# A change to a kernel

A Trainium2 kernel in raw Bass. Each change is traced through the code before it is run; then its result is given, and at the end why.

## The inputs

From the reference program:

~~~python
kernel_name = 'mk_flamingo_gated_d2_seqx_r8_3b1b01'
~~~

The reference program's inputs, by name, type and shape:

~~~text
x: float32 [16, 64, 512]
ctx_4096: float32 [16, 64, 512]
pos_BxS2: int32 [16, 64]
mask_BxSxS2_ik0: int32 [16, 64, 64]
mask_BxSxS2_ff0: float32 [16, 64, 64]
g_xattn: float32 [2]
g_ffn: float32 [2]
L0_xattn_Wq: float32 [512, 4096]
L0_xattn_Wk: float32 [512, 1024]
L0_xattn_Wv: float32 [512, 1024]
L0_xattn_Wo: float32 [4096, 512]
L0_ffn_A: float32 [8, 16, 512]
L0_ffn_B: float32 [8, 512, 16]
L0_ffn_Wr: float32 [8, 512]
L0_ffn_br: float32 [8]
L1_xattn_wq: float32 [512, 4096]
L1_xattn_wk: float32 [512, 1024]
L1_xattn_wv: float32 [512, 1024]
L1_xattn_wo: float32 [4096, 512]
L1_ffn_gate_t: int32 [1792, 512]
L1_ffn_up_t: int32 [1792, 512]
L1_ffn_down_t: int32 [512, 1792]
L1_ffn_gate_s: float32 [1792]
L1_ffn_up_s: float32 [1792]
L1_ffn_down_s: float32 [512]
~~~

## The kernel

This version passes the check below. Parts that the changes do not touch are left out, as marked.

~~~python
from contextlib import ExitStack
import concourse.bass as bass
from concourse import mybir
P = 128
F32 = mybir.dt.float32
F32R = mybir.dt.float32r
I32 = mybir.dt.int32
U8 = mybir.dt.uint8
ALU = mybir.AluOpType
ACT = mybir.ActivationFunctionType
AX_X = mybir.AxisListType.X
BATCH, SEQ, DM = 16, 64, 512
TOK = BATCH * SEQ
NT = TOK // P
KC = DM // P
HALF = TOK // 2
D = 128
NG, HPG = 8, 4
SCALE = float(D) ** -0.5
MAX_POS = 512
# ... lines 21 to 29 left out
class Group:
    def __init__(self, added, register=None, least=1):
        self.added, self.register, self.least = added, register, least
    def __add__(self, n):
        return Group(self.added + n, self.register, self.least)
    def within(self, first, end):
        return self.register is not None or first <= self.added < end
    def number(self, per_group, c):
        c += self.added * per_group
        return c if self.register is None else self.register * per_group + c
    def count(self, per_group, c):
        assert self.register is None or (self.least + self.added) * per_group + c > 0
        return self.number(per_group, c)
# ... lines 43 to 61 left out
UNITS = [u for t in STEPS for u in PROJ[t]]
# ... lines 63 to 82 left out
class Norm:
    def __init__(self, nc, sems, m, name, x_res, xn_parts, ring, banks, ident):
        self.nc, self.x_res, self.xn_parts, self.ring, self.banks, self.ident = nc, x_res, xn_parts, ring, banks, ident
# ... lines 86 to 90 left out
    def vector_stats(self, dve, t, low=None):
        self.nc.vector.bn_stats(self.stats[:, t % 2, :], self.x_res[:, t, :]).then_inc(self.stats_done, 1)
        if low is not None and low >= 0:
# ... lines 94 to 99 left out
    def vector_variance(self, dve, t):
        dve.wait_ge(self.aggr_done, t + 1)
        self.nc.vector.tensor_scalar(self.var_eps[:, t:t + 1], self.mv[:, t, 1:2], EPS, None, ALU.add).then_inc(self.eps_done, 1)
# ... lines 103 to 106 left out
    def pool_rstd(self, pool, t):
        pool.wait_ge(self.eps_done, 2 * t + 2)
        self.nc.gpsimd.tensor_tensor(self.rstd[:, t:t + 1], self.var_eps[:, t:t + 1], self.power[:, t:t + 1], ALU.pow).then_inc(self.rstd_ready, 1)
        pool.wait_ge(self.rstd_ready, 2 * t + 1)
        self.nc.gpsimd.tensor_tensor(self.shift[:, t:t + 1], self.minus_mean[:, t:t + 1], self.rstd[:, t:t + 1], ALU.mult).then_inc(self.rstd_ready, 1)
    def scalar_apply(self, act, t):
# ... lines 113 to 115 left out
        self.nc.scalar.activation(self.ring[:, t % 2, :], self.x_res[:, t, :], ACT.Identity, bias=self.shift[:, t:t + 1],
# ... lines 117 to 125 left out
    def scalar_high(self, act, t):
        act.wait_ge(self.tr_done, t + 1)
        self.nc.scalar.activation(self.xn_parts[0][:, :, t * P:(t + 1) * P], by_chunk(self.banks[t % len(self.banks)][:]),
                                  ACT.Copy).then_inc(self.hi, 1)
# ... lines 130 to 133 left out
class Weights:
# ... lines 135 to 144 left out
    def source(self, which, g, layer):
        if g.register is None:
            layer = g.added // NG
        return self.arrays[layer][which], g + -NG * layer
    def load_wq(self, sp, g, h, layer):
        w, i = self.source(0, g, layer)
# ... lines 151 to 153 left out
    def load_wk(self, sp, g, layer):
        w, i = self.source(1, g, layer)
        wait_count(sp, self.wk_lo, g, 1, 0)
        sp.dma_start(self.wk_raw[:], w.rearrange("(c p) n -> p c n", p=P)[:, :, bass.ds(i.number(D, 0), D)]).then_inc(self.wk_loaded, 16)
    def load_wv(self, sp, g, layer):
        w, i = self.source(2, g, layer)
        wait_count(sp, self.wv_lo, g, 1, 0)
        sp.dma_start(self.wv_raw[:], w.rearrange("(c p) n -> p c n", p=P)[:, :, bass.ds(i.number(D, 0), D)]).then_inc(self.wv_loaded, 16)
    def load_wo(self, sp, g, layer):
        w, i = self.source(3, g, layer)
# ... lines 164 to 166 left out
    def high_wq(self, act, g, h):
        wait_count(act, self.wq_loaded[h % 2], g, 32, 16 * (h // 2) + 16)
        self.nc.scalar.activation(self.wq[0][:, h], self.wq_raw[:, h % 2], ACT.Copy).then_inc(self.wq_hi, 1)
    def high_wk(self, act, g):
        wait_count(act, self.wk_loaded, g, 16, 16)
        self.nc.scalar.activation(self.wk[0][:], self.wk_raw[:], ACT.Copy).then_inc(self.wk_hi, 1)
    def high_wv(self, act, g):
        wait_count(act, self.wv_loaded, g, 16, 16)
        self.nc.scalar.activation(self.wv[0][:], self.wv_raw[:], ACT.Copy).then_inc(self.wv_hi, 1)
    def high_wo(self, act, g):
        wait_count(act, self.wo_loaded, g, 16, 16)
        for h in (0, 2, 1, 3):
            self.nc.scalar.activation(self.wo[0][:, h], self.wo_raw[:, h], ACT.Copy).then_inc(self.wo_hi, 1)
# ... lines 180 to 188 left out
    def low_wo_pool(self, pool, g):
        for i, h in enumerate((0, 1)):
            wait_count(pool, self.wo_hi, g, HPG, 2 * i + 1)
            self.nc.gpsimd.tensor_tensor(self.wo[1][:, h], self.wo_raw[:, h], self.wo[0][:, h].bitcast(F32), ALU.subtract).then_inc(self.wo_lo_pool, 1)
    def low_wo_vector(self, dve, g):
        for i, h in enumerate((2, 3)):
            wait_count(dve, self.wo_hi, g, HPG, 2 * i + 2)
            self.nc.vector.tensor_tensor(self.wo[1][:, h], self.wo_raw[:, h], self.wo[0][:, h].bitcast(F32), ALU.subtract).then_inc(self.wo_lo_dve, 1)
def load_phase(nc, sems, w, ctx_in, x_in, pos_in, tab_in, tab1_in, gx_in, gf_in, mask_in, x_res, ctx_parts, xn_parts, tables, rope1,
               x_mask, hidden, shown, gates, ident):
    with ExitStack() as c:
# ... lines 200 to 207 left out
        rowid = m.sb("rowid", [P, MAX_POS // P])
        onehot = m.sb("onehot", [P, MAX_POS // P, TOK], F32R)
        tab = m.sb("tab", [P, MAX_POS // P, 2, D])
        tab_parts = m.parts("tab", [P, MAX_POS // P, 2, D])
        gate_raw = m.sb("gate_raw", [P, 4])
        tr = [m.bank(f"ld_tr{i}") for i in range(3)]
        norm = Norm(nc, sems, m, "n0_", x_res, xn_parts, ring, [m.bank(f"ld_nt{i}") for i in range(3)], ident)
        tb = [m.bank(f"ld_tb{i}") for i in range(2)]
        x_loaded = [sems(f"ld_x{t}") for t in range(NT)]
        ctx_loaded = [sems(f"ld_ctx{t}") for t in range(NT)]
        pos_loaded, tab_loaded, rope_loaded, gate_loaded, mask_loaded = (sems("ld_" + n) for n in ("pos", "tab", "rope", "gate", "mask"))
        ident_zero, ident_ready, rowid_ready = (sems("ld_" + n) for n in ("id0", "id1", "rowid"))
        ctx_tr, ctx_hi, ctx_lo = (sems("ld_" + n) for n in ("ctx_tr", "ctx_hi", "ctx_lo"))
        tab_hi_ready, tab_lo_ready, pos_step, onehot_ready, tab_mm, tab_out, gate_done, mask_done = (
            sems("ld_" + n) for n in ("tab_hi", "tab_lo", "pos_step", "onehot", "tab_mm", "tab_out", "gates", "mask_done"))
        first = Group(0)
        block = c.enter_context(nc.Block())
        @block.sync
        def _(sp):
            sp.dma_start(pos_i[:], pos_in).then_inc(pos_loaded, 16)
            for t in range(NT):
                sp.dma_start(x_res[:, t, :], x_in[t * P:(t + 1) * P, :]).then_inc(x_loaded[t], 16)
                if t >= 2:
# ... lines 231 to 237 stand in the diff
            w.load_wk(sp, first, 0)
            w.load_wv(sp, first, 0)
            for half in range(2):
                sp.dma_start(x_mask[half * SEQ:(half + 1) * SEQ].bitcast(I32), mask_in.rearrange("b q k -> q b k")).then_inc(mask_loaded, 16)
            w.load_wo(sp, first, 0)
            w.load_wq(sp, first, 2, 0)
            sp.dma_start(rope1[:], tab1_in).then_inc(rope_loaded, 16)
            sp.wait_ge(rope_loaded, 16)
        @block.scalar
        def _(act):
            def table_out(n):
                act.wait_ge(tab_mm, n + 1)
                nc.scalar.activation(tables[:, n // 2, n % 2 * HALF:(n % 2 + 1) * HALF], tb[n % 2][:], ACT.Copy).then_inc(tab_out, 1)
            for t in range(2):
                act.dma_start(ctx_nat[:, t % CTX_SLOTS, :], ctx_in[t * P:(t + 1) * P, :]).then_inc(ctx_loaded[t], 16)
            act.dma_start(gate_raw[:, 0:2], gx_in).then_inc(gate_loaded, 16)
            act.dma_start(gate_raw[:, 2:4], gf_in).then_inc(gate_loaded, 16)
            norm.scalar_apply(act, 0)
            for t in range(NT + 2):
# ... lines 257 to 274 stand in the diff
        def _(pool):
            nc.gpsimd.memset(ident[:], 0.0).then_inc(ident_zero, 1)
            pool.wait_ge(ident_zero, 1)
            nc.gpsimd.affine_select(out=ident[:], in_=ident[:], compare_op=ALU.not_equal, fill=1.0, base=0,
                                    pattern=[[-1, P]], channel_multiplier=1).then_inc(ident_ready, 1)
            nc.gpsimd.iota(rowid_i[:], pattern=[[P, MAX_POS // P]], base=0, channel_multiplier=1).then_inc(rowid_ready, 1)
# ... lines 281 to 287 stand in the diff
        @block.vector
        def _(dve):
            def low_ctx(t):
                dve.wait_ge(ctx_hi, t + 1)
                nc.vector.tensor_tensor(ctx_parts[1][:, :, t * P:(t + 1) * P], by_chunk(tr[t % 3][:]),
                                        ctx_parts[0][:, :, t * P:(t + 1) * P].bitcast(F32), ALU.subtract).then_inc(ctx_lo, 1)
            dve.wait_ge(rowid_ready, 1)
            nc.vector.tensor_copy(rowid[:], rowid_i[:]).then_inc(pos_step, 1)
            dve.wait_ge(pos_loaded, 16)
            nc.vector.tensor_copy(posf[:], pos_i[:]).then_inc(pos_step, 1)
            dve.wait_ge(pos_step, 2)
            nc.vector.tensor_scalar(wrap, posf[:], 0.0, float(MAX_POS), ALU.is_lt, ALU.mult).then_inc(pos_step, 1)
            dve.wait_ge(x_loaded[0], 16)
            norm.vector_stats(dve, 0)
            dve.wait_ge(pos_step, 3)
            nc.vector.tensor_tensor(posf[:], posf[:], wrap, ALU.add).then_inc(pos_step, 1)
            dve.wait_ge(pos_step, 4)
            nc.vector.tensor_scalar(wrap, posf[:], 0.0, float(MAX_POS - 1), ALU.max, ALU.min).then_inc(pos_step, 1)
            dve.wait_ge(x_loaded[1], 16)
            norm.vector_stats(dve, 1)
            dve.wait_ge(pos_step, 5)
            for q in range(MAX_POS // P):
                nc.vector.tensor_scalar(onehot[:, q, :], wrap, rowid[:, q:q + 1], None, ALU.is_equal).then_inc(onehot_ready, 1)
            for t in range(NT + 2):
                if t < NT:
                    low_ctx(t)
                if t + 2 < NT:
                    dve.wait_ge(x_loaded[t + 2], 16)
                    norm.vector_stats(dve, t + 2, t - 2)
                else:
                    norm.vector_low(dve, t - 2)
            dve.wait_ge(mask_loaded, 32)
            nc.vector.tensor_scalar(hidden[:], x_mask[:].bitcast(I32), 0, None, ALU.is_equal).then_inc(mask_done, 1)
            nc.vector.tensor_scalar(shown[:], x_mask[:].bitcast(I32), 0, None, ALU.not_equal).then_inc(mask_done, 1)
        @block.tensor
        def _(pe):
            def rotary_table(pe, n):
                table, h = n // 2, n % 2
                if n == 0:
                    pe.wait_ge(onehot_ready, MAX_POS // P)
                    pe.wait_ge(tab_lo_ready, 1)
                if table:
                    pe.wait_ge(tab_out, h + 1)
                steps = [(q, part) for q in range(MAX_POS // P) for part in tab_parts]
                for i, (q, part) in enumerate(steps):
                    last = nc.tensor.matmul(tb[h][:], part[:, q, table, :], onehot[:, q, h * HALF:(h + 1) * HALF],
                                            start=(i == 0), stop=(i == len(steps) - 1))
                last.then_inc(tab_mm, 1)
            pe.wait_ge(ident_ready, 1)
            for t in range(NT + 2):
                if t < NT:
                    pe.wait_ge(ctx_loaded[t], 16)
                    if t >= 3:
                        pe.wait_ge(ctx_lo, t - 2)
                    for k in range(KC):
                        last = nc.tensor.transpose(tr[t % 3][:, k * P:(k + 1) * P], ctx_nat[:, t % CTX_SLOTS, k * P:(k + 1) * P], ident[:])
# ... lines 344 to 351 stand in the diff
            sem(n) for n in ("proj_done", "s_done", "t_done", "pv_done", "o_done"))
        self.rot_ready, self.sin_done, self.cos_done, self.rope_done, self.vT_ready, self.v_hi, self.v_lo = (
            sem(n) for n in ("rot_ready", "sin_done", "cos_done", "rope_done", "vT_ready", "v_hi", "v_lo"))
        self.s_read, self.s_masked, self.mx_ready, self.shifted, self.exp_ready, self.total_ready, self.inv_ready, self.prob_ready = (
            sem(n) for n in ("s_read", "s_masked", "mx_ready", "shifted", "exp_ready", "total_ready", "inv_ready", "prob_ready"))
        self.probT_hi, self.probT_lo, self.oT_hi, self.oT_lo, self.acc_done = (
            sem(n) for n in ("probT_hi", "probT_lo", "oT_hi", "oT_lo", "acc_done"))
class TernaryRange:
    DOWN, GATE, UP = range(3)
    GROUPS = NFP
    LOADS = {2: (DOWN, UP), 6: (GATE,)}
    LOOKS = {4: ((DOWN, 0),), 5: ((DOWN, 1), (UP, 0)), 7: ((UP, 1), (GATE, 0)), 0: ((GATE, 1),)}
    ORDER = sum(LOOKS.values(), ())
    PER_GROUP = len(ORDER)
    def __init__(self, nc, sem, first_group, places, largest, gate_in, up_in, down_in):
        self.nc, self.first_group, self.places, self.largest = nc, first_group, places, largest
        self.views = (down_in.rearrange("(c p) f -> p c f", p=P), gate_in.rearrange("(f p) d -> p f d", p=P), up_in.rearrange("(f p) d -> p f d", p=P))
        self.loaded = [sem(f"range_{n}_loaded") for n in ("down", "gate", "up")]
        self.looked, self.folded = sem("range_looked"), sem("range_folded")
    def due(self, g):
        return g.within(self.first_group, self.first_group + self.GROUPS)
    def load(self, sp, g, t):
        if t not in self.LOADS or not self.due(g):
            return
        n = g + -self.first_group
        pair = n + 1 if n.register is not None else Group((n.added + 1) % NFP)
# ... lines 378 to 388 left out
    def look(self, dve, g, t):
# ... lines 390 to 393 left out
        n = g + -self.first_group
# ... lines 395 to 402 left out
            self.nc.vector.tensor_tensor(self.largest[:, 0, :], self.largest[:, 0, :], self.largest[:, 1, :], ALU.max).then_inc(self.folded, 1)
    def setup(self, dve):
        self.nc.vector.memset(self.largest[:, 0, :], 0.0).then_inc(self.folded, 1)
def attention_phase(nc, sems, layer, w, sig, masks, cos, sin, gate, x_res, xn_parts, ctx_parts, prefetch, int_range, ident):
    first_group, end_group = layer * NG, (layer + 1) * NG
    with ExitStack() as c:
        m = Chip(nc, c)
        name = f"a{layer}_"
        qT = m.sb(name + "qT", [P, BATCH, HPG, SEQ])
        kT = m.sb(name + "kT", [P, BATCH, SEQ])
        vT = m.sb(name + "vT", [P, HALF])
        v = m.parts(name + "v", [P, NT, D])
        rot = m.sb(name + "rot", [P, 2, HALF])
        qcos = m.sb(name + "qcos", [P, HALF])
        sc = m.sb(name + "sc", [P, 256])
        prob = m.sb(name + "prob", [P, 2, 256])
        probT = m.parts(name + "probT", [P, 2, 256])
        oT = m.parts(name + "oT", [P, 2, HPG, 2, SEQ])
        mx, total, inv = (m.sb(name + n, [P, 4]) for n in ("mx", "total", "inv"))
        proj_bank = [m.bank(f"{name}proj{i}") for i in range(2)]
        s_bank, t_bank, o_bank = (m.bank(name + n) for n in ("s", "t", "o"))
        pv_bank = [m.bank(f"{name}pv{i}") for i in range(2)]
        norm = Norm(nc, sems, m, f"n{layer + 1}_" if layer == 0 else "n3_", x_res, xn_parts, rot, proj_bank, ident)
        def in_layer(g):
# ... lines 427 to 432 stand in the diff
            return g.register is None and g.added == end_group - 1 and 1 <= t < NT - 1
        def heads_of(unit):
            kind, h, half = unit
            b = slice(half * (BATCH // 2), (half + 1) * (BATCH // 2))
            return qT[:, b, h, :] if kind == "q" else kT[:, b, :]
        def unit_at(g, t, which):
            if len(PROJ[t]) > which and in_layer(proj_group(g, t)):
                return proj_group(g, t), PROJ[t][which]
            return None
        o_scaled = sems(name + "o_scaled")
        scaled = (qcos, vT)
        block = c.enter_context(nc.Block())
        def run_steps(eng, step):
            def body(g):
                for t in STEPS:
                    step(g if t >= 2 else g + 1, t)
            body(Group(first_group - 1))
            body(Group(first_group))
            with eng.Fori(first_group + 1, end_group - 2) as g:
                body(Group(0, g, first_group + 1))
            body(Group(end_group - 2))
            body(Group(end_group - 1))
            step(Group(end_group), 2)
            step(Group(end_group), 3)
        @block.sync
        def _(sp):
            def step(g, t):
                if t == 2:
                    for h in range(2):
                        if weights_due(g + 2):
                            w.load_wq(sp, g + 2, h, layer)
                elif t == 3 and weights_due(g + 2):
                    w.load_wv(sp, g + 2, layer)
                elif t == 4 and weights_due(g + 2):
                    w.load_wk(sp, g + 2, layer)
                elif t == 0 and weights_due(g + 1):
                    w.load_wq(sp, g + 1, 2, layer)
                elif t == 1 and weights_due(g + 1):
                    w.load_wq(sp, g + 1, 3, layer)
                    w.load_wo(sp, g + 1, layer)
                if int_range:
                    int_range.load(sp, g, t)
            if layer == 0:
                w.load_wq(sp, Group(0), 3, layer)
            run_steps(sp, step)
            if layer == 0:
                sp.wait_ge(sig.rope_done, end_group * NR)
            prefetch(sp)
        @block.tensor
        def _(pe):
            def project(g, t, which):
                if (found := unit_at(g, t, which)) is None:
# ... lines 485 to 488 left out
                before, gb = (UNITS[j - 2], g) if j >= 2 else (UNITS[j - 2], g + -1)
                if before[0] == "v":
                    wait_count(pe, sig.vT_ready, gb, 2, before[2] + 1)
                elif before[0] == "x":
                    wait_count(pe, sig.v_lo, gb, 2, before[2] + 1)
                else:
                    wait_count(pe, sig.cos_done, gb, NR, ROPES.index(before) + 1)
# ... lines 496 to 500 left out
                else:
# ... lines 502 to 504 left out
                    elif kind == "k":
# ... lines 506 to 546 left out
            def output(g, t):
# ... lines 548 to 552 left out
                if by_pool(g, t - 1):
                    pe.wait_ge(o_scaled, t - 1)
                else:
                    wait_count(pe, sig.acc_done, g, NT, t)
# ... lines 557 to 561 left out
            def step(g, t):
# ... lines 563 to 568 left out
                n = norm_step(g, t)
                if n == 3:
                    pe.wait_ge(sig.v_lo, 2 * end_group)
                    pe.wait_ge(sig.cos_done, NR * end_group)
                if 3 <= n < NT + 3:
                    norm.tensor_transpose(pe, n - 3)
            run_steps(pe, step)
        @block.scalar
        def _(act):
            def rotate_or_copy(g, t, which):
                if (found := unit_at(g, t, which)) is None:
# ... lines 580 to 584 left out
                if kind == "v":
                    nc.scalar.activation(vT[:], bank[:], ACT.Copy).then_inc(sig.vT_ready, 1)
                elif kind == "x":
                    wait_count(act, sig.pv_done, g + -1, NT, NT // 2 * (half + 1))
                    tiles = slice(NT // 2 * half, NT // 2 * (half + 1))
                    nc.scalar.activation(v[0][:, tiles, :], bank[:].rearrange("p (t d) -> p t d", d=D), ACT.Copy).then_inc(sig.v_hi, 1)
                else:
                    r = ROPES.index(unit)
                    wait_count(act, sig.rope_done, g, NR, r - 1)
                    nc.scalar.activation(rot[0:64, r % 2, :], bank[64:128, :], ACT.Copy).then_inc(sig.rot_ready, 1)
                    nc.scalar.activation(rot[64:128, r % 2, :], bank[0:64, :], ACT.Copy).then_inc(sig.rot_ready, 1)
# ... lines 596 to 600 left out
            def probs_high(g, t):
                if not in_layer(g):
                    return
                wait_count(act, sig.t_done, g, NT, t + 1)
                nc.scalar.activation(probT[0][:, t % 2, :], t_bank[:, 0:256], ACT.Copy).then_inc(sig.probT_hi, 1)
            def heads_high(g, t):
                if not in_layer(g):
                    return
                wait_count(act, sig.pv_done, g, NT, t + 1)
                for b2 in range(2):
                    nc.scalar.activation(oT[0][:, t % 2, :, b2, :], by_batch(pv_bank[b2][:, 0:256]), ACT.Copy).then_inc(sig.oT_hi, 1)
            def scale_output(g, t):
                if by_pool(g, t):
                    if t == 1:
                        act.wait_ge(sig.rope_done, NR * end_group)
                        act.wait_ge(sig.v_lo, 2 * end_group)
                    act.wait_ge(sig.o_done, g.added * NT + t + 1)
                    if t >= 3:
                        act.wait_ge(sig.acc_done, g.added * NT + t - 1)
                    nc.scalar.activation(scaled[t % 2][:], o_bank[:], ACT.Copy, scale=gate).then_inc(o_scaled, 1)
            def split_wq(g, h):
                if weights_due(g):
                    wait_count(act, sig.proj_done, g + -1, NU, UNITS.index(("q", h, 1)) + 1)
                    w.high_wq(act, g, h)
            def split_k_or_v(g, kind):
                if weights_due(g):
# ... lines 627 to 633 stand in the diff
                n = norm_step(g, t)
                gb, tb = back(g, t)
                heads_high(gb, tb)
                rotate_or_copy(gb, tb, 1)
                if 4 <= n < NT + 4:
                    norm.scalar_high(act, n - 4)
                probs_high(g, t)
                if 3 <= n < NT + 3:
# ... lines 642 to 665 stand in the diff
            run_steps(act, step)
        @block.gpsimd
        def _(pool):
            def times_sin(g, t, which):
                if (found := unit_at(g, t, which)) is None or found[1][0] not in "qk":
                    return
                g, unit = found
                r = ROPES.index(unit)
                wait_count(pool, sig.rot_ready, g, 2 * NR, 2 * r + 2)
                nc.gpsimd.tensor_tensor(by_batch(rot[:, r % 2, :]), by_batch(rot[:, r % 2, :]), sin(unit[2]), ALU.mult).then_inc(sig.sin_done, 1)
            def step(g, t):
# ... lines 677 to 708 stand in the diff
            run_steps(pool, step)
        @block.vector
        def _(dve):
            def rotary_or_low(g, t, which):
                if (found := unit_at(g, t, which)) is None:
                    return
                g, unit = found
                kind, _, half = unit
                bank = proj_bank[UNITS.index(unit) % 2]
                if kind == "x":
                    wait_count(dve, sig.v_hi, g, 2, half + 1)
                    tiles = slice(NT // 2 * half, NT // 2 * (half + 1))
                    nc.vector.tensor_tensor(v[1][:, tiles, :], bank[:].rearrange("p (t d) -> p t d", d=D), v[0][:, tiles, :].bitcast(F32),
                                            ALU.subtract).then_inc(sig.v_lo, 1)
                if kind not in "qk":
                    return
                r = ROPES.index(unit)
                wait_count(dve, sig.rot_ready, g, 2 * NR, 2 * r + 2)
                wait_count(dve, sig.rope_done, g, NR, r)
                nc.vector.tensor_tensor(by_batch(qcos[:]), by_batch(bank[:]), cos(half), ALU.mult).then_inc(sig.cos_done, 1)
                wait_count(dve, sig.cos_done, g, NR, r + 1)
                wait_count(dve, sig.sin_done, g, NR, r + 1)
                wait_count(dve, sig.s_done, g + -1, NT, NT // 2 * (half + 1))
                nc.vector.tensor_tensor(heads_of(unit), by_batch(qcos[:]), by_batch(rot[:, r % 2, :]), ALU.add).then_inc(sig.rope_done, 1)
            def softmax(g, t, n):
                low, stats = 4 <= n < NT + 4, 2 <= n < NT + 2
                if stats and not in_layer(g):
                    dve.wait_ge(sig.acc_done, (end_group - 1) * NT + n - 1)
                    norm.vector_stats(dve, n - 2, n - 4)
                    return
                if low and not in_layer(g):
                    norm.vector_low(dve, n - 4)
# ... lines 741 to 750 left out
                if len(masks) == 2:
# ... lines 752 to 754 left out
                    nc.vector.scalar_tensor_tensor(out=pairs, in0=for_tile(masks[1]), scalar=-1e9, in1=pairs,
                                                   op0=ALU.mult, op1=ALU.add).then_inc(sig.s_masked, 1)
                    wait_count(dve, sig.s_masked, g, NT, t + 1)
                else:
                    nc.vector.scalar_tensor_tensor(out=pairs, in0=bank, scalar=SCALE, in1=for_tile(masks[0]),
                                                   op0=ALU.mult, op1=ALU.add).then_inc(sig.s_read, 1)
# ... lines 761 to 767 left out
                if low:
                    norm.vector_low(dve, n - 4)
                wait_count(dve, sig.exp_ready, g, NT, t + 1)
                nc.vector.reduce_sum(total[:], pr4, AX_X).then_inc(sig.total_ready, 1)
                if stats:
                    dve.wait_ge(sig.acc_done, (end_group - 1) * NT + n - 1)
                    nc.vector.bn_stats(norm.stats[:, n % 2, :], x_res[:, n - 2, :]).then_inc(norm.stats_done, 1)
                wait_count(dve, sig.total_ready, g, NT, t + 1)
                nc.vector.reciprocal(inv[:], total[:]).then_inc(sig.inv_ready, 1)
                if stats:
                    norm.vector_aggregate(dve, n - 2)
                wait_count(dve, sig.inv_ready, g, NT, t + 1)
                nc.vector.tensor_tensor(pr4, pr4, inv[:].unsqueeze(2).to_broadcast(rows), ALU.mult).then_inc(sig.prob_ready, 1)
                if stats:
                    norm.vector_variance(dve, n - 2)
            def probs_low(g, t):
                if not in_layer(g):
                    return
                wait_count(dve, sig.probT_hi, g, NT, t + 1)
                nc.vector.tensor_tensor(probT[1][:, t % 2, :], t_bank[:, 0:256], probT[0][:, t % 2, :].bitcast(F32), ALU.subtract)\
                  .then_inc(sig.probT_lo, 1)
            def heads_low(g, t):
                if not in_layer(g):
                    return
                for b2 in range(2):
                    wait_count(dve, sig.oT_hi, g, 2 * NT, 2 * t + b2 + 1)
                    nc.vector.tensor_tensor(oT[1][:, t % 2, :, b2, :], by_batch(pv_bank[b2][:, 0:256]),
                                            oT[0][:, t % 2, :, b2, :].bitcast(F32), ALU.subtract).then_inc(sig.oT_lo, 1)
            def accumulate(g, t):
                if not in_layer(g) or by_pool(g, t):
                    return
                wait_count(dve, sig.o_done, g, NT, t + 1)
                nc.vector.scalar_tensor_tensor(out=x_res[:, t, :], in0=o_bank[:], scalar=gate, in1=x_res[:, t, :],
                                               op0=ALU.mult, op1=ALU.add).then_inc(sig.acc_done, 1)
            def step(g, t):
                n = norm_step(g, t)
                gb, tb = back(g, t)
                heads_low(gb, tb)
                rotary_or_low(gb, tb, 1)
                probs_low(g, t)
# ... lines 808 to 817 stand in the diff
                int_range.setup(dve)
            run_steps(dve, step)
def low_rank_phase(nc, sems, a_nat, wr_nat, b_nat, br, prefetched, mask_in, x_mask, x_res, xn_parts, gates, ident):
    RD = RH * RR
    with ExitStack() as c:
        m = Chip(nc, c)
        aT, wrT = m.parts("lr_aT", [P, KC, RD]), m.parts("lr_wrT", [P, KC, RH])
        bT = m.sb("lr_bT", [P, DM])
        spread = m.sb("lr_spread", [RH, RH, RR])
        low, low_scored = m.sb("lr_low", [P, TOK]), m.sb("lr_low_scored", [P, TOK])
        logitT, scoreT = m.sb("lr_logitT", [RH, TOK]), m.sb("lr_scoreT", [RH, TOK])
        logit, shifted, expd, score = (m.sb("lr_" + n, [P, NT, RH]) for n in ("logit", "shifted", "expd", "score"))
        mx, total, inv = (m.sb("lr_" + n, [P, NT]) for n in ("mx", "total", "inv"))
        gate = m.sb("lr_gate", [P, 1])
        ring, scaled = m.sb("lr_ring", [P, 2, DM]), m.sb("lr_scaled", [P, 2, DM])
        tr, low_bank, r_bank, o_bank = ([m.bank(f"lr_{n}{i}") for i in range(2)] for n in ("tr", "low", "r", "o"))
        norm = Norm(nc, sems, m, "n2_", x_res, xn_parts, ring, tr, ident)
        wt_tr, wt_hi, wt_lo, bT_ready, router_done, logitT_ready, low_done, low_ready, rows_tr, chain, scores_tr, scoreT_ready, spread_ready, spread_done = (
            sems("lr_" + n) for n in ("wt_tr", "wt_hi", "wt_lo", "bT", "router", "logitT", "low_done", "low_ready", "rows_tr", "chain",
                                      "scores_tr", "scoreT", "spread", "spread_done"))
        low_scored_ready, o_done, o_scaled, added, gate_ready, mask_loaded = (
            sems("lr_" + n) for n in ("low_scored", "o_done", "o_scaled", "added", "gate", "mask"))
        block = c.enter_context(nc.Block())
        WT = ((tr[0][:, 0:KC * RD], aT), (tr[1][:, 0:KC * RH], wrT))
# ... lines 842 to 849 left out
        def _(pe):
# ... lines 851 to 885 left out
            for t in range(NT + 3):
                if t < NT:
                    pe.wait_ge(low_scored_ready, t // (NT // 2) + 1)
                    if t >= 2:
                        pe.wait_ge(o_scaled, t - 1)
                    nc.tensor.matmul(o_bank[t % 2][:], low_scored[:, t * P:(t + 1) * P], bT[:], start=True, stop=True).then_inc(o_done, 1)
                if t >= 3:
                    if t == 3:
                        pe.wait_ge(low_scored_ready, 2)
                    norm.tensor_transpose(pe, t - 3)
        @block.scalar
        def _(act):
            for n in (1, 0):
                bank, weights = WT[n]
                act.wait_ge(wt_tr, 2 - n)
                nc.scalar.activation(weights[0][:].rearrange("p c n -> p (c n)"), bank, ACT.Copy).then_inc(wt_hi, 1)
            act.wait_ge(wt_tr, 3)
            nc.scalar.activation(bT[:], o_bank[0][:], ACT.Copy).then_inc(bT_ready, 1)
            act.wait_ge(router_done, 1)
            for half in range(2):
                nc.scalar.activation(logitT[:, columns(half)], r_bank[half][0:RH, :], ACT.Copy).then_inc(logitT_ready, 1)
            act.wait_ge(low_done, 1)
            nc.scalar.activation(low[:, columns(0)], low_bank[0][:], ACT.Copy).then_inc(low_ready, 1)
            act.wait_ge(chain, 3)
            nc.scalar.activation(expd[:], shifted[:], ACT.Exp).then_inc(chain, 1)
            nc.scalar.activation(low[:, columns(1)], low_bank[1][:], ACT.Copy).then_inc(low_ready, 1)
            act.wait_ge(scores_tr, 1)
            for half in range(2):
                nc.scalar.activation(scoreT[:, columns(half)], r_bank[half][0:RH, :], ACT.Copy).then_inc(scoreT_ready, 1)
            act.wait_ge(gate_ready, 1)
            for t in range(NT + 3):
                if t < NT:
                    act.wait_ge(o_done, t + 1)
                    if t >= 2:
                        act.wait_ge(added, t - 1)
                    nc.scalar.activation(scaled[:, t % 2, :], o_bank[t % 2][:], ACT.Copy, scale=gate[:, 0:1]).then_inc(o_scaled, 1)
                if 2 <= t < NT + 2:
                    norm.scalar_apply(act, t - 2)
                if t >= 3:
                    norm.scalar_high(act, t - 3)
        @block.gpsimd
        def _(pool):
            norm.pool_setup(pool)
            for t in range(NT + 1):
                if t < NT:
                    pool.wait_ge(o_scaled, t + 1)
                    nc.gpsimd.tensor_tensor(x_res[:, t, :], scaled[:, t % 2, :], x_res[:, t, :], ALU.add).then_inc(added, 1)
                if t >= 1:
                    norm.pool_rstd(pool, t - 1)
        @block.vector
        def _(dve):
# ... lines 937 to 946 left out
            nc.vector.tensor_tensor(logit[:], o_bank[1][:, 0:NT * RH].rearrange("p (t h) -> p t h", h=RH), br.unsqueeze(1).to_broadcast(tiles),
                                    ALU.add).then_inc(chain, 1)
# ... lines 949 to 962 left out
            for t in range(NT + 4):
                if t < NT:
                    dve.wait_ge(added, t + 1)
                    norm.vector_stats(dve, t, t - 4)
                else:
                    norm.vector_low(dve, t - 4)
# ... lines 969 to 971 left out
def ternary_phase(nc, sems, gate_in, up_in, down_in, down_s_in, first_pair, scales_nat, largest, prefetched, x_res,
                  xn_parts, gates, out, ident):
    with ExitStack() as c:
# ... lines 975 to 995 left out
        cast, tr_done, w_hi, w_lo, prod_done, silu_ready, hid_ready, h_hi, h_lo, d_done, acc_done, acc_zero, down_s_ready, others_added, widest_done, widest_tr, table_loaded, final, final_pool, written = (
# ... lines 997 to 1007 left out
        class Pair(Group):
            def valid(self):
                return self.register is not None or 0 <= self.added < NFP
# ... lines 1011 to 1015 left out
        def nxt(i, n=1):
            return Pair(i.added + n, i.register, i.least)
        @block.sync
        def _(sp):
            def load(i):
# ... lines 1021 to 1023 left out
                for n, view in enumerate((gate_v, up_v)):
                    if i.register is not None or i.added > 0:
# ... lines 1026 to 1033 left out
            for t in range(NT):
# ... lines 1035 to 1038 left out
                sp.dma_start(out[t * P:(t + 1) * P, :], x_res[:, t, :]).then_inc(written, 16)
            sp.wait_ge(written, 16 * NT)
        @block.tensor
        def _(pe):
# ... lines 1043 to 1066 left out
            def down(i, first_tile, plan):
# ... lines 1068 to 1071 left out
                for t in range(first_tile, first_tile + 2):
                    wait_count(pe, acc_done, i, NT, t - 1)
# ... lines 1074 to 1078 left out
            def iteration(i, plan):
# ... lines 1080 to 1088 left out
                if i.register is None and i.added == NFP - 1:
# ... lines 1090 to 1117 left out
        def _(act):
            def high_part(i, n):
# ... lines 1120 to 1123 left out
                nc.scalar.activation(w_parts[w][0][:, f, :], tr[n % 2][:], ACT.Copy).then_inc(w_hi, 1)
# ... lines 1125 to 1129 left out
            def hidden_high(i, n):
# ... lines 1131 to 1133 left out
                nc.scalar.activation(hid_parts[0][:, f, half * HALF:(half + 1) * HALF], hid[:, n % 2, :], ACT.Copy).then_inc(h_hi, 1)
            def iteration(i):
                nc.scalar.activation(pair_scale[:], scales[:, 0, bass.ds(i.number(2, 0), 2)], ACT.Copy).then_inc(pair_scale_ready, 1)
                silu_of(i, 0)
                if i.register is None and i.added == 0:
# ... lines 1139 to 1151 left out
                if not (i.register is None and i.added == NFP - 1):
# ... lines 1153 to 1157 left out
            nc.scalar.activation(scales[:], d_bank[0][:, 0:2 * FFT].rearrange("p (n f) -> p n f", n=2), ACT.Copy).then_inc(scales_ready, 1)
# ... lines 1159 to 1165 left out
        def _(pool):
            nc.gpsimd.memset(acc[:], 0.0).then_inc(acc_zero, 1)
            pool.wait_ge(down_s_ready, 1)
            for t in range(NT):
                pool.wait_ge(acc_done, NT * (NFP - 2) + t + 1)
                nc.gpsimd.tensor_tensor(acc[:, t, :], acc[:, t, :], down_sg[:], ALU.mult).then_inc(others_added, 1)
                pool.wait_ge(others_added, 2 * t + 1)
                nc.gpsimd.tensor_tensor(x_res[:, t, :], acc[:, t, :], x_res[:, t, :], ALU.add).then_inc(others_added, 1)
            for t in BY_POOL:
                pool.wait_ge(others_added, 2 * t + 2)
                pool.wait_ge(acc_done, NT * (NFP - 1) + t + 1)
                nc.gpsimd.tensor_tensor(x_res[:, t, :], acc[:, t, :], x_res[:, t, :], ALU.add).then_inc(final_pool, 1)
        @block.vector
        def _(dve):
            def cast_to_float(i, n):
                wait_count(dve, loaded[n], i, 16, 16 if n == 2 else 0)
                wait_count(dve, tr_done, i, len(TR), (-2, -2, 0)[n])
                first = n < 2 and i.register is None and i.added == 0
# ... lines 1184 to 1206 left out
            def accumulate(i, t):
# ... lines 1208 to 1210 left out
                if not (i.register is None and i.added == NFP - 1):
                    nc.vector.tensor_tensor(acc[:, t, :], d_bank[t % 2][:], acc[:, t, :], ALU.add).then_inc(acc_done, 1)
                    return
                dve.wait_ge(others_added, 2 * t + 2)
                nc.vector.tensor_tensor(acc[:, t, :], d_bank[t % 2][:], down_sg[:], ALU.mult).then_inc(acc_done, 1)
                dve.wait_ge(acc_done, NT * (NFP - 1) + t + 1)
                if t not in BY_POOL:
                    nc.vector.tensor_tensor(x_res[:, t, :], acc[:, t, :], x_res[:, t, :], ALU.add).then_inc(final, 1)
            def iteration(i, plan):
                last = i.register is None and i.added == NFP - 1
                def low_part(i, n):
                    if plan is WIDE:
# ... lines 1223 to 1260 left out
            def feed_forward(plan):
                if plan is WIDE:
# ... lines 1263 to 1279 left out
def flamingo(nc, a, out):
    with ExitStack() as c:
# ... lines 1282 to 1293 left out
        x_res = m.sb("x_res", [P, NT, DM])
# ... lines 1295 to 1321 left out
        with ExitStack() as during_attention:
# ... lines 1323 to 1327 left out
            load_phase(nc, sems, w, a["ctx_4096"].rearrange("b s d -> (b s) d"), a["x"].rearrange("b s d -> (b s) d"),
                       a["pos_BxS2"].rearrange("b s -> (b s)").unsqueeze(0).to_broadcast([P, TOK]), a["tables"], a["table1"],
                       a["g_xattn"].unsqueeze(0).to_broadcast([P, 2]), a["g_ffn"].unsqueeze(0).to_broadcast([P, 2]),
                       a["mask_BxSxS2_ik0"], x_res, ctx_parts, xn_parts, tables, rope1, x_mask, hidden, shown, gates, ident)
            phase_ends()
            attention_phase(nc, sems, 0, w, sig, (shown, hidden), half_of(0), half_of(1), gates[:, 0:1], x_res, xn_parts, ctx_parts,
                            prefetch_low_rank, None, ident)
            phase_ends()
            low_rank_phase(nc, sems, a_nat, wr_nat, b_nat, br, prefetched, a["mask_BxSxS2_ff0"], x_mask, x_res, xn_parts, gates, ident)
            phase_ends()
            int_range = TernaryRange(nc, lasting_sem, NG, integers, largest, gate_in, up_in, down_in)
            attention_phase(nc, sems, 1, w, sig, (x_mask,), every_batch(0), every_batch(1), gates[:, 1:2], x_res, xn_parts, ctx_parts,
                            prefetch_ternary, int_range, ident)
            phase_ends()
        ternary_phase(nc, sems, gate_in, up_in, down_in, a["L1_ffn_down_s"], integers, scales_nat, largest,
                      prefetched, x_res, xn_parts, gates, out, ident)
# ... lines 1344 to 1370 left out
~~~

## The check

Each version is built for the chip and then run in the instruction-level simulator with its race detector on. The run must end, and the outputs must be finite and agree with the reference within bounds. A version can fail by a data race, a semaphore race, a deadlock, NaN or inf, wrong values, a read of memory that it has not written, or a refusal by the build. The simulator fills memory that was never written with NaN and refuses most reads of bytes that still belong to an earlier tile. The race detector takes semaphore waits and drains, with what follows from them, as order. Queue order serves between TensorE's matmuls and transposes, except in the row-tile case below; on another engine it does not order a compute instruction's write after an earlier compute instruction's read, whatever the distance. It also counts as data races, when nothing orders them, two engines on one PSUM bank and 32-partition quadrant, reads included; two matmuls from different row tiles of one tiling mode into one bank and quadrant; and two Pool instructions in which different Q7 cores both read or both write the same 16 partitions, the cores being counted from each operand's start partition. A wait on an engine's compute instruction covers its earlier compute instructions. Most reads of SBUF or PSUM bytes last written under another tensor's name are refused, padding included.

## Change 1, to the kernel above

~~~diff
--- before.py
+++ after.py
@@ -231,7 +231,7 @@
                     if t >= CTX_SLOTS:
                         sp.wait_ge(ctx_tr, t - CTX_SLOTS + 1)
                     sp.dma_start(ctx_nat[:, t % CTX_SLOTS, :], ctx_in[t * P:(t + 1) * P, :]).then_inc(ctx_loaded[t], 16)
-                if t == 3:
+                if t == 1:
                     sp.dma_start(tab[:], tab_in).then_inc(tab_loaded, 16)
             w.load_wq(sp, first, 0, 0)
             w.load_wq(sp, first, 1, 0)
@@ -257,18 +257,17 @@
                 if t < NT:
                     act.wait_ge(ctx_tr, t + 1)
                     nc.scalar.activation(ctx_parts[0][:, :, t * P:(t + 1) * P], by_chunk(tr[t % 3][:]), ACT.Copy).then_inc(ctx_hi, 1)
+                if t == 1:
+                    act.wait_ge(tab_loaded, 16)
+                    nc.scalar.activation(tab_parts[0][:], tab[:], ACT.Copy).then_inc(tab_hi_ready, 1)
                 if t + 1 < NT:
                     norm.scalar_apply(act, t + 1)
                 if t >= 2:
                     norm.scalar_high(act, t - 2)
-                if t == 3:
-                    act.wait_ge(tab_loaded, 16)
-                    nc.scalar.activation(tab_parts[0][:], tab[:], ACT.Copy).then_inc(tab_hi_ready, 1)
                 if t == 6:
                     w.high_wq(act, first, 0)
-                if t >= NT - 1:
-                    table_out(t - NT + 1)
-            table_out(3)
+                if 5 <= t < 9:
+                    table_out(t - 5)
             act.wait_ge(gate_loaded, 32)
             nc.scalar.activation(gates[:], gate_raw[:], ACT.Tanh).then_inc(gate_done, 1)
         @block.gpsimd
@@ -281,7 +280,7 @@
             norm.pool_setup(pool)
             for t in range(NT):
                 norm.pool_rstd(pool, t)
-                if t == 5:
+                if t == 1:
                     pool.wait_ge(tab_hi_ready, 1)
                     nc.gpsimd.tensor_tensor(tab_parts[1][:], tab[:], tab_parts[0][:].bitcast(F32), ALU.subtract).then_inc(tab_lo_ready, 1)
             w.low_wq(pool, first, 0)
@@ -344,8 +343,8 @@
                     last.then_inc(ctx_tr, 1)
                 if t >= 2:
                     norm.tensor_transpose(pe, t - 2)
-                if t >= NT - 2:
-                    rotary_table(pe, t - NT + 2)
+                if 4 <= t < 8:
+                    rotary_table(pe, t - 4)
 class AttentionSignals:
     def __init__(self, sem):
         self.proj_done, self.s_done, self.t_done, self.pv_done, self.o_done = (
@@ -427,6 +426,10 @@
             return g.within(first_group, end_group)
         def weights_due(g):
             return g.within(first_group + 1, min(end_group, LAYERS * NG - 1) + 1)
+        def wo_due(g):
+            return g.within(first_group + 1, end_group)
+        def in_prologue(g):
+            return g.register is None and g.added == first_group - 1
         def norm_step(g, t):
             return -1 if g.register is not None else (g.added - end_group + 1) * NT + t
         def by_pool(g, t):
@@ -627,7 +630,7 @@
                     wait_count(act, sig.proj_done, g + -1, NU, UNITS.index((kind, 0, 1)) + 1)
                     (w.high_wk if kind == "k" else w.high_wv)(act, g)
             def split_wo(g):
-                if weights_due(g):
+                if wo_due(g) or g.added == first_group:
                     wait_count(act, sig.o_done, g, NT, 0)
                     w.high_wo(act, g)
             def step(g, t):
@@ -642,24 +645,24 @@
                     norm.scalar_apply(act, n - 3)
                 exponentials(*ahead(g, t))
                 rotate_or_copy(g, t, 0)
+                scale_output(gb, tb)
                 if t in SPLIT_Q:
                     split_wq(g + SPLIT_Q[t][0], SPLIT_Q[t][1])
                 if t == 2:
                     split_k_or_v(g + 1, "v")
                 if t == 3:
                     split_k_or_v(g + 1, "k")
-                if t == 0:
+                if t == 0 and wo_due(g):
                     split_wo(g)
-                if g.register is None and g.added == -1:
+                if in_prologue(g):
                     first_splits(t)
-                scale_output(gb, tb)
             def first_splits(t):
-                if t in (2, 3):
+                if t == 5:
+                    split_wo(Group(first_group))
+                if layer == 0 and t in (2, 3):
                     w.high_wq(act, Group(0), t)
-                elif t == 4:
+                elif layer == 0 and t == 4:
                     w.high_wv(act, Group(0))
-                elif t == 5:
-                    w.high_wo(act, Group(0))
             if layer == 0:
                 w.high_wq(act, Group(0), 1)
                 w.high_wk(act, Group(0))
@@ -677,32 +680,32 @@
                 gb, tb = back(g, t)
                 times_sin(gb, tb, 1)
                 times_sin(g, t, 0)
+                n = norm_step(g, t)
+                if 2 <= n < NT + 2:
+                    norm.pool_rstd(pool, n - 2)
+                if by_pool(gb, tb):
+                    pool.wait_ge(o_scaled, tb)
+                    nc.gpsimd.tensor_tensor(x_res[:, tb, :], scaled[tb % 2][:], x_res[:, tb, :], ALU.add).then_inc(sig.acc_done, 1)
                 if t in SPLIT_Q and weights_due(g + SPLIT_Q[t][0]):
                     w.low_wq(pool, g + SPLIT_Q[t][0], SPLIT_Q[t][1])
                 if t == 2 and weights_due(g + 1):
                     w.low_wv(pool, g + 1)
                 if t == 3 and weights_due(g + 1):
                     w.low_wk(pool, g + 1)
-                if t == 0 and weights_due(g):
+                if t == 0 and wo_due(g):
                     w.low_wo_pool(pool, g)
-                if g.register is None and g.added == -1:
+                if in_prologue(g):
                     first_splits(t)
-                n = norm_step(g, t)
-                if 2 <= n < NT + 2:
-                    norm.pool_rstd(pool, n - 2)
-                if by_pool(gb, tb):
-                    pool.wait_ge(o_scaled, tb)
-                    nc.gpsimd.tensor_tensor(x_res[:, tb, :], scaled[tb % 2][:], x_res[:, tb, :], ALU.add).then_inc(sig.acc_done, 1)
             def first_splits(t):
-                if t == 2:
+                if t == 5:
+                    w.low_wo_pool(pool, Group(first_group))
+                if layer == 0 and t == 2:
                     w.low_wq(pool, Group(0), 2)
                     w.low_wk(pool, Group(0))
-                elif t == 3:
+                elif layer == 0 and t == 3:
                     w.low_wq(pool, Group(0), 3)
-                elif t == 4:
+                elif layer == 0 and t == 4:
                     w.low_wv(pool, Group(0))
-                elif t == 5:
-                    w.low_wo_pool(pool, Group(0))
             norm.pool_setup(pool)
             if layer == 0:
                 w.low_wq(pool, Group(0), 1)
@@ -808,10 +811,10 @@
                 softmax(*ahead(g, t), n)
                 rotary_or_low(g, t, 0)
                 accumulate(gb, tb)
-                if t == 0 and weights_due(g):
+                if t == 0 and wo_due(g):
                     w.low_wo_vector(dve, g)
-                if t == 6 and g.register is None and g.added == -1:
-                    w.low_wo_vector(dve, Group(0))
+                if t == 6 and in_prologue(g):
+                    w.low_wo_vector(dve, Group(first_group))
                 if int_range:
                     int_range.look(dve, g, t)
             if int_range:
~~~

### Trace

1. Inventory, in diff order.
 - Load, sync: the `tab` DMA moves from t==3 to t==1 (`tab_loaded`).
 - Load, scalar: the `tab_parts[0]` copy moves to t==1, ahead of `scalar_apply(2)`. `table_out(n)` runs at t=5..8 and the trailing `table_out(3)` goes (`tab_mm`, `tab_out`, `tb`).
 - Load, pool: the `tab_parts[1]` subtract moves to t==1 (`tab_hi_ready`, `tab_lo_ready`).
 - Load, tensor: `rotary_table(n)` runs at t=4..7.
 - Attention: new `wo_due` and `in_prologue`.
 - Scalar, pool and vector: the wo split of a layer's first group moves into that layer's prologue (`wo_hi`, `wo_lo_pool`, `wo_lo_dve`, buffers `wo[0]`, `wo[1]`, `wo_raw`).
 - Scalar: `scale_output` moves before the splits. Pool: rstd and the residual add move before the `low_w*` calls.

2. Do the early table splits make a cycle? Scalar does `scalar_apply(0)` before its loop and `scalar_apply(1)` at t=0, so it needs pool's rstd(0) and rstd(1). Pool issues both before `pool.wait_ge(tab_hi_ready, 1)` at its t=1. Scalar at t=1 then waits `ctx_tr` 2, which needs only the context loads and the identity, and `tab_loaded` 16, issued by sync before its first `ctx_tr` wait can arise for two or more slots. After the copy, scalar asks for rstd(2), which pool issues after the subtract. The chain runs forward only. The writers of `tab`, `tab_parts[0]` and `tab_parts[1]` each precede their readers through `tab_loaded`, `tab_hi_ready` and `tab_lo_ready`.

3. Tables on the tensor queue. n=0 at PE t=4 waits `onehot_ready` 4, which vector issues before its loop, and `tab_lo_ready` 1. n=1 at t=5 has its own bank `tb[1]`. n=2 at t=6 waits `tab_out` 1, given by scalar at t=5 after `ctx_tr` 6 (PE t=5), `scalar_apply(6)` and `scalar_high(3)`. Can `scalar_apply(6)` wait on something behind n=2? It reuses ring slot 0, last read by norm transpose 4, which PE issues at t=6 before `rotary_table(2)`. That closes.
 n=3 at t=7 waits `tab_out` 2 from scalar t=6. That step needs `scalar_apply(7)` (norm transpose 5, issued at PE t=7 before n=3) and `high_wq(first, 0)`. The wq load follows sync's loop, whose last `ctx_tr` wait is 8 - CTX_SLOTS, at most 6 for two slots or more, and PE t=5 meets it.

4. Bank order and last trip. `table_out(0..3)` run at t=5,6,7,8 after `tab_mm` 1..4, produced at PE t=4..7. Bank `tb[h]` is rewritten only after `tab_out` h+1. All four outputs are emitted because the scalar loop runs to t=9; the lost trailing call is covered by t=8.

5. Which groups does each wo split now reach? With NG=8, layer 0 has `wo_due` for 1..7 and `weights_due` for 1..8; layer 1 has 9..15 for both. Register groups return true. The prologue adds group 0 in layer 0 and group 8 in layer 1. So 0..15 are each split once: in layer 0 `step(Group(8), 0)` skips, and in layer 1 `step(Group(8), 0)` skips too. Scalar, pool and vector apply the same test, so `wo_hi` reaches 4 per group and each low semaphore 2 per group.

6. Is the prologue reached? `body(Group(first_group - 1))` passes g for t>=2, so `in_prologue` holds at t=5 and t=6: added -1 in layer 0 and 7 in layer 1. In layer 0 a group with added 7 is not the prologue, since `first_group` is 0. `first_splits` is defined outside `if layer == 0`, so layer 1 can call it; its group 0 splits are guarded by `layer == 0`.

7. Group 8 across the phases. The load is at `step(Group(7), 1)` in layer 0: `weights_due(8)` gives `load_wo(8)`. Layer 1 scalar waits `wo_loaded` 8*16+16 = 144 inside `high_wo`, and `o_done` 64, the full count of layer 0, before writing `wo[0]`. Pool then waits `wo_hi` 33 and 35, vector 34 and 36. The counters run in absolute groups over both layers, as `sig` and `w` are passed to both. Group 0's wait is for count 0, the same shape as `load_wk(first)`.

8. `wo_raw` must now hold group 8 through the low-rank phase. Could another tensor use those bytes? `w` is passed to both attention calls inside `during_attention`, so it stays allocated. Layer 0's prefetch starts after `rope_done` 64 by the printed line, which does not order the old wo split either, so it cannot have been reusing `wo_raw` under that line alone. The body of `prefetch_low_rank` and the waits of `load_wo` are left out.

9. Next loader: sync at `step(Group(8), 1)` in layer 1 loads wo of group 9 and must follow the low parts of 8. Those now come from pool at (7,5) and vector at (7,6). Do they depend on that sync step? They need scalar at (7,5), whose group 8 q, k and v weights came in layer 0. Sync's own earlier steps issue the loads at t=2..4 and 0 first. No ring is visible.

10. Waits removed with the layer 0 split of group 8: scalar `o_done` 64 and `wo_loaded` 144, pool `wo_hi` 33 and 35, vector 34 and 36. Vector's `accumulate(7,7)` has its own `wait_count(dve, sig.o_done, ...)`. Pool's later rstd calls wait `eps_done`. Scalar's `scalar_high` waits `tr_done`, and the transposes behind it sit after the projections on the tensor queue. Nothing loses its only order.

11. The moved `scale_output`: `by_pool` holds only for the last group's tiles 1..6. `back` is evidently one step, since the stats of tile n-2 wait before `accumulate(gb, tb)`. Could its `o_done` wait depend on a split now behind it? At those steps the remaining splits serve group 8 or nothing, and no projection of group 8 runs in layer 0, by `in_layer`. `rope_done` and `v_lo` totals depend on rotations, sines and a copy to `v[0]` that all stand earlier on their queues.

12. Pool's moved block keeps rstd before the add. rstd(n-2) needs vector's variance, which needs `acc_done` of tile n-2, added one step earlier. `acc_done` keeps its order of increments: vector tile 0, then PE's wait for tile 1, pool tiles 1..6, and vector tile 7 after its wait for 63. No two writers become unordered.

13. Legality: no new operand, dtype, tile or engine; the same calls run at other places. Space is unchanged.

14. Weighing: no printed line gives a failure. The riskiest new access is the layer 1 read of `wo_raw` and write of `wo[0]` for group 8, closed by `wait_count(act, self.wo_loaded, g, 16, 16)` and the `o_done` wait in `split_wo`. The remaining risk is in the left-out waits. The forecast is a pass.

Verdict before the run: it passes the check (chance of passing: 88 in 100).

### Result

The version passed the check.

## Why change 1 passed

A near version deadlocked:

~~~text
DeadlockException: Deadlock detected!
simulate(): machine quiescent with 37 timeline(s) still parked — deadlock:
  core 0 I-174: parked on SemWait { wait: SyncWait { sync_type: semaphore, id: 176, ant_name: Some("ld_tab_hi"), wait_mode: sem_ge_imm, wait_value: Some(1), wait_reg: None }, receive_overhead_ns: 35 }
  core 0 I-251: parked on SemWait { wait: SyncWait { sync_type: semaphore, id: 174, ant_name: Some("ld_ctx_hi"), wait_mode: sem_ge_imm, wait_value: Some(3), wait_reg: None }, receive_overhead_ns: 7 }
[cut]
~~~

From that version to this one:

~~~diff
--- before.py
+++ after.py
@@ -258,11 +258,11 @@
                     act.wait_ge(ctx_tr, t + 1)
                     nc.scalar.activation(ctx_parts[0][:, :, t * P:(t + 1) * P], by_chunk(tr[t % 3][:]), ACT.Copy).then_inc(ctx_hi, 1)
+                if t == 1:
+                    act.wait_ge(tab_loaded, 16)
+                    nc.scalar.activation(tab_parts[0][:], tab[:], ACT.Copy).then_inc(tab_hi_ready, 1)
                 if t + 1 < NT:
                     norm.scalar_apply(act, t + 1)
                 if t >= 2:
                     norm.scalar_high(act, t - 2)
-                if t == 1:
-                    act.wait_ge(tab_loaded, 16)
-                    nc.scalar.activation(tab_parts[0][:], tab[:], ACT.Copy).then_inc(tab_hi_ready, 1)
                 if t == 6:
                     w.high_wq(act, first, 0)
~~~

The riskiest place is the order inside the scalar engine's load step t=1. There the copy `nc.scalar.activation(tab_parts[0][:], tab[:], ACT.Copy).then_inc(tab_hi_ready, 1)` now stands before `norm.scalar_apply(act, t + 1)`.

Pool issues `pool_rstd(0)` and `pool_rstd(1)`, then stops at `pool.wait_ge(tab_hi_ready, 1)`; `pool_rstd(2)` comes later. `scalar_apply(2)` reads `self.shift`, which `pool_rstd(2)` writes; its own wait is in left-out lines. Before the copy, scalar needs only rstd 0 and 1, `ctx_tr` 2 and `tab_loaded` 16, so nothing it needs lies behind pool's wait.

The near version put the copy after `scalar_apply(2)`. Scalar then waited for pool's rstd 2 while pool waited for scalar's copy. The message shows I-174 parked on `ld_tab_hi` 1, likely pool. It shows I-251 parked on `ld_ctx_hi` 3, likely vector's `low_ctx(2)`, since scalar never reached t=2. Scalar's own entry is not among the printed ones.

The rule comes from the code and the message: each engine passes its waits in program order, so two engines must not each wait for an increment behind the other's wait. In the kernel before the change, pool waited after `pool_rstd(5)`, while scalar at t=3 had asked only up to `scalar_apply(4)` before the copy, so the same later position was harmless.

On a chip. No chip run of this version is shown, and a pass in the simulator leaves that open.

The trace in hindsight. The forecast was right, and step 2 decided it: pool issues rstd 0 and 1 before its wait, and scalar asks for rstd 2 only after the copy. Step 8 is false in "starts after `rope_done` 64": the line is `sp.wait_ge(sig.rope_done, end_group * NR)`, and four q heads and one k, each in two halves, make NR 10, so the value is 80. Steps 8 and 9 rested partly on left-out lines, the body of `prefetch_low_rank` and the waits of `load_wo`. Step 11 guessed that `back` is one step. The pass settles these doubts for the simulator's check, including the group 8 split held over the low-rank phase.

To carry over. When a split shared by two engines moves earlier in their loops, list what each engine has issued before its wait, and check that the producer asks for nothing the other engine issues after that wait; here one call's position inside step t=1 decides it.
